# A change to a kernel

A Trainium2 kernel in Tile for eight cores. Each change is traced through the code before it is run; then its result is given, and at the end why.

## The inputs

From the reference program:

~~~python
kernel_name = 'mk_adaln_d1_jaxref_r8_2129ae'
~~~

The reference program's inputs, by name, type and shape, before any split over the cores:

~~~text
L0_attn_x: bfloat16 [32, 256, 128]
L0_attn_conv_w: bfloat16 [4, 1, 128]
L0_attn_conv_b: bfloat16 [128]
L0_attn_Wp: bfloat16 [128, 128]
L0_attn_bp: bfloat16 [128]
L0_attn_Ws: bfloat16 [128, 64]
L0_attn_bs: bfloat16 [64]
L0_attn_A_log: bfloat16 [64]
L0_attn_dt_log: bfloat16 [64]
L0_attn_Wo: bfloat16 [64, 128]
L0_attn_bo: bfloat16 [128]
L0_ffn_Wr: bfloat16 [128, 64]
L0_ffn_br: bfloat16 [64]
L0_ffn_Wup: bfloat16 [64, 128, 32]
L0_ffn_bup: bfloat16 [64, 32]
L0_ffn_Wgate: bfloat16 [64, 128, 32]
L0_ffn_bgate: bfloat16 [64, 32]
L0_ffn_Wdown: bfloat16 [64, 32, 128]
L0_ffn_bdown: bfloat16 [64, 128]
L0_c: bfloat16 [32, 128]
L0_wmod: bfloat16 [128, 768]
~~~

## The kernel

This version passes the check below.

~~~python
from contextlib import ExitStack
import numpy as np
import concourse.bass as bass
from concourse import mybir
from concourse.libnrt import PhysicalAddress
from concourse.replica_groups import get_dma_mask_from_physical, logical_to_physical_core_id
F32 = mybir.dt.float32
BF = mybir.dt.bfloat16
I32 = mybir.dt.int32
AF = mybir.ActivationFunctionType
OP = mybir.AluOpType
AX = mybir.AxisListType
ET = mybir.EngineType
GRID = [-2.2, -1.5, -0.8, -0.5, -0.2, -0.13, -0.075, -0.048,
        -0.015, 0.019, 0.063, 0.2, 0.3, 0.46, 1.0, 1.9]
K = len(GRID)
KV, KP = 9, 1
GROUPS = [list(range(8))]
HALVED = 14
DIRECT = (2, 5, 8, 10)
LNEXP = "natural_log_exp_and_others"
SILU = "silu_and_others"
def input_shard_spec():
    eight = ("core_a", "core_b", "hbm")
    return {"L0_attn_x": (eight, None, None), "L0_c": (eight, None)}
def kernel(tc, ins, outs):
    nc = tc.nc
    V, S, G, T = nc.vector, nc.scalar, nc.gpsimd, nc.tensor
    out = outs[0]
    x = ins["L0_attn_x"]
    with tc.sbuf_pool(name="w", bufs=1) as wp, tc.sbuf_pool(name="rot", bufs=3) as rot, \
            ExitStack() as stack, tc.tile_pool(name="dr", bufs=1, space=bass.MemoryType.DRAM) as dr, \
            tc.manual_schedule(engines={ET.PE, ET.Activation, ET.DVE, ET.Pool, ET.SP}):
        def sb(name, shape, dt=F32):
            return wp.tile(shape, dt, name=name)
        psa = tc.psum_pool(name="psa", bufs=1)
        pools = [psa.__enter__()]
        def bank(name, n=512, dt=F32, tag="a", bufs=7):
            return pools[0].tile([128, n], dt, name=name, tag=tag, bufs=bufs)
        def big(name, x=False):
            if x:
                return pools[2].tile([128, 2, 512], F32, name=name, tag="bigx", bufs=1)
            return pools[1].tile([128, 2, 512], F32, name=name, tag="big", bufs=2)
        def one(name):
            return pools[3].tile([128, 512], F32, name=name, tag="one", bufs=2)
        def small(name, n=512, dt=F32):
            return pools[1].tile([128, n], dt, name=name, tag="sm", bufs=2) if len(pools) > 1 else bank(name, n, dt)
        def row(name):
            return ins[name].rearrange("(o n) -> o n", o=1)
        class Gather:
            def __init__(self, dst):
                self.dst = dst
                self.ctx = tc.collective(replica_groups=GROUPS, shared_outs=[dst], sems=1)
                self.cc = self.ctx.__enter__()
                self.n = 0
            def send(self, dst, src):
                self.cc.remote_dma_broadcast_einops(dst, src, remote_sem=self.cc.sems[0], repeat="R p f -> S p R f")
                self.n += 16
            def wait(self):
                self.cc.wait_inc(self.cc.sems[0], self.n, acquire=[self.dst])
                self.ctx.__exit__(None, None, None)
        y, a = nc.sync, nc.scalar
        rowsA = sb("rowsA", [16, 128], BF)
        V.memset(rowsA[:], 0.0)
        epst = sb("epst", [128, 1])
        V.memset(epst[:], 1e-5)
        xs = sb("xs", [128, 4, 2, 128], BF)
        rowsB = sb("rowsB", [32, 128], BF)
        rowsC = sb("rowsC", [4, 128], BF)
        wmod = sb("wmod", [128, 768], BF)
        wpj = sb("wpj", [128, 2, 64], BF)
        ws = sb("ws", [128, 64], BF)
        wo2 = sb("wo2", [128, 128], BF)
        wr = sb("wr", [128, 64], BF)
        br1 = sb("br1", [1, 64], BF)
        bob = sb("bob", [1, 128], BF)
        bdn = sb("bdn", [128, 128], BF)
        wup = sb("wup", [128, 16, 4, 32], BF)
        wgt = sb("wgt", [128, 16, 4, 32], BF)
        wdn = sb("wdn", [128, 16, 128], BF)
        for half, eng in ((0, y), (1, a)):
            eng.dma_start(out=xs[:, 2 * half:2 * half + 2].rearrange("p b j d -> p b (j d)"),
                          in_=x[2 * half:2 * half + 2].rearrange("b (p j) d -> p b (j d)", j=2))
        a.dma_start(out=rowsC[:], in_=ins["L0_c"][:, :])
        S.preload_act_table_set(LNEXP)
        y.dma_start(out=wmod[:], in_=ins["L0_wmod"][:, :])
        y.dma_start(out=rowsA[0:4, :], in_=ins["L0_attn_conv_w"].rearrange("k o d -> (k o) d"))
        y.dma_start(out=rowsA[4:5, :], in_=row("L0_attn_conv_b"))
        y.dma_start(out=rowsA[5:7, 0:64], in_=ins["L0_attn_bp"].rearrange("(c n) -> c n", c=2))
        y.dma_start(out=rowsA[7:8, 0:64], in_=row("L0_attn_bs"))
        y.dma_start(out=rowsA[8:9, 0:64], in_=row("L0_attn_A_log"))
        y.dma_start(out=rowsA[9:10, 0:64], in_=row("L0_attn_dt_log"))
        y.dma_start(out=wpj[:], in_=ins["L0_attn_Wp"].rearrange("d (c n) -> d c n", c=2))
        y.dma_start(out=ws[:], in_=ins["L0_attn_Ws"][:, :])
        y.dma_start(out=wo2[0:64, :], in_=ins["L0_attn_Wo"][:, :])
        y.dma_start(out=wo2[64:128, :], in_=ins["L0_attn_Wo"][:, :])
        y.dma_start(out=bob[:], in_=row("L0_attn_bo"))
        y.dma_start(out=br1[:], in_=row("L0_ffn_br"))
        y.dma_start(out=wr[:], in_=ins["L0_ffn_Wr"][:, :])
        y.dma_start(out=rowsB[0:16, :].rearrange("g (e h) -> g e h", e=4), in_=ins["L0_ffn_bup"].rearrange("(e g) h -> g e h", e=4))
        y.dma_start(out=rowsB[16:32, :].rearrange("g (e h) -> g e h", e=4), in_=ins["L0_ffn_bgate"].rearrange("(e g) h -> g e h", e=4))
        for e in range(4):
            sl = slice(e * 16, e * 16 + 16)
            y.dma_start(out=wup[:, :, e, :], in_=ins["L0_ffn_Wup"][sl].rearrange("g d h -> d g h"))
            y.dma_start(out=wgt[:, :, e, :], in_=ins["L0_ffn_Wgate"][sl].rearrange("g d h -> d g h"))
        for e in range(4):
            y.dma_start(out=wdn[e * 32:e * 32 + 32], in_=ins["L0_ffn_Wdown"][e * 16:e * 16 + 16].rearrange("g h d -> h g d"))
        for h in range(2):
            y.dma_start(out=bdn[h * 64:h * 64 + 64, :], in_=ins["L0_ffn_bdown"][:, :])
        iot = sb("iot", [128, 128], I32)
        G.iota(iot[:], [[1, 128]], base=128, channel_multiplier=-1)
        ones1 = sb("ones1", [1, 512], BF)
        G.memset(ones1[:], 1.0)
        warm = sb("warm", [128, 512], BF)
        G.memset(warm[:], 0.0)
        hT = sb("hT", [128, 4, 260], BF)
        G.memset(hT[:, :, 0:3], 0.0)
        addc = sb("addc", [128, 24])
        G.memset(addc[:], 0.0)
        G.memset(addc[:, 4:8], 1.0)
        G.memset(addc[:, 12:16], 1.0)
        onesf = sb("onesf", [128, 128])
        G.memset(onesf[:], 1.0)
        identb = sb("identb", [128, 128], BF)
        V.tensor_scalar(identb[:], iot[:], 128.0, None, OP.is_equal)
        m64 = sb("m64", [128, 128], I32)
        V.tensor_single_scalar(m64[:], iot[:], 63, OP.bitwise_and)
        hsum = sb("hsum", [128, 128], F32)
        V.tensor_scalar(hsum[:], m64[:], 0.0, None, OP.is_equal)
        identf = sb("identf", [128, 128], F32)
        V.tensor_scalar(identf[:], iot[:], 128.0, None, OP.is_equal)
        def ln_stats(mv, st, src):
            for i in range(4):
                V.bn_stats(st[:, i, :], src(i))
            for i in range(4):
                V.bn_aggr(mv[:, i, :], st[:, i, :])
        def ln_rs(rs, mv):
            S.activation(rs[:], mv[:, :, 1], AF.Ln, bias=epst[:, 0:1])
            S.activation(rs[:], rs[:], AF.Exp, scale=-0.5)
        def ln_nm(nm, mv, rs):
            V.scalar_tensor_tensor(nm[:], mv[:, :, 0], -1.0, rs[:], OP.mult, OP.mult)
        L = {}
        for n, k in (("a", 8), ("b0", 4), ("b1", 4)):
            L[n] = (sb("mv" + n, [128, k, 2]), sb("st" + n, [128, k, 6]), sb("rs" + n, [128, k]), sb("nm" + n, [128, k]))
        wps = bank("wps", tag="heat", bufs=1)
        def heat(n):
            for i in range(n):
                T.matmul(wps[:], lhsT=warm[:, 0:128], rhs=warm[:], start=True, stop=True)
        def bn(mv, st, src):
            for i in range(4):
                V.bn_stats(st[:, i, :], src(i))
        def aggr(mv, st):
            for i in range(4):
                V.bn_aggr(mv[:, i, :], st[:, i, :])
        mv, st, rs, nm = L["a"]
        heat(5)
        cpc = small("cpc", 4, BF)
        T.transpose(cpc[:, 0:4], rowsC[:], identb[0:4, 0:4])
        cT = sb("cT", [128, 4])
        sil = sb("sil", [128, 4])
        for i in range(8):
            V.bn_stats(st[:, i, :], xs[:, i // 2, i % 2, :])
            if i == 6:
                V.tensor_copy(cT[:], cpc[:, 0:4])
        S.activation(sil[:], cT[:], AF.Exp, scale=-1.0)
        for i in range(8):
            V.bn_aggr(mv[:, i, :], st[:, i, :])
        ln_rs(rs, mv)
        V.tensor_scalar(sil[:], sil[:], 1.0, None, OP.add)
        V.reciprocal(sil[:], sil[:])
        V.tensor_tensor(sil[:], sil[:], cT[:], OP.mult)
        ln_nm(nm, mv, rs)
        wmf = sb("wmf", [128, 768])
        for i in range(3):
            G.tensor_copy(wmf[:, i * 256:i * 256 + 256], wmod[:, i * 256:i * 256 + 256])
        mps = small("mps", 24)
        order = (0, 1, 3, 4, 2, 5)
        def modmm(js):
            for j in js:
                q = order[j]
                T.matmul(mps[:, 4 * j:4 * j + 4], lhsT=wmf[:, q * 128:(q + 1) * 128], rhs=sil[:], start=True, stop=True)
        heat(4)
        modmm((0, 1))
        modc = sb("modc", [128, 24])
        xh = sb("xh", [128, 8, 128], BF)
        ptA = [bank(f"ptA{i}", 512, BF) for i in range(2)]
        def norm(eng, dst, src, rs, nm, i):
            if eng is S:
                S.activation(dst, src, AF.Identity, scale=rs[:, i:i + 1], bias=nm[:, i:i + 1])
            else:
                eng.tensor_scalar(dst, src, rs[:, i:i + 1], nm[:, i:i + 1], OP.mult, OP.add)
        for i in range(8):
            norm((V, S, V, G)[i % 4], xh[:, i, :], xs[:, i // 2, i % 2, :], rs, nm, i)
        V.tensor_tensor(modc[:, 0:8], mps[:, 0:8], addc[:, 0:8], OP.add)
        def tA(i):
            b = i // 2
            T.transpose(ptA[b % 2][:, (b // 2) * 256 + (i % 2) * 128:(b // 2) * 256 + (i % 2) * 128 + 128],
                        xh[:, i, :], identb[:])
        heat(1)
        for i in range(4):
            tA(i)
        heat(1)
        cpa = small("cpa", 16, BF)
        T.transpose(cpa[:, 0:16], rowsA[:], identb[0:16, 0:16])
        for i in range(4, 8):
            tA(i)
        mpg = small("mpg", 16)
        def modmm2(js):
            for j in js:
                T.matmul(mpg[:, 4 * j - 8:4 * j - 4], lhsT=wmf[:, order[j] * 128:(order[j] + 1) * 128], rhs=sil[:], start=True, stop=True)
        modmm2((4, 5))
        cols = sb("cols", [128, 16])
        V.tensor_copy(cols[:], cpa[:, 0:16])
        wpk = sb("wpk", [128, 4, 2, 64], BF)
        cbcol = sb("cbcol", [128, 1], BF)
        for k in (0, 1):
            G.tensor_scalar(wpk[:, k], wpj[:], cols[:, k:k + 1], 0.0, OP.mult, OP.add)
        V.tensor_copy(cbcol[:], cols[:, 4:5])
        for k in (2, 3):
            V.tensor_scalar(wpk[:, k], wpj[:], cols[:, k:k + 1], None, OP.mult)
        for b in range(4):
            src = ptA[b % 2][:, (b // 2) * 256:(b // 2) * 256 + 256].rearrange("d (j p) -> d p j", j=2)
            dst = hT[:, b, 3:259].rearrange("d (p j) -> d p j", j=2)
            if b % 2 == 0:
                S.activation(dst, src, AF.Identity, scale=modc[:, 4 + b:5 + b], bias=modc[:, b:b + 1])
            else:
                V.tensor_scalar(dst, src, modc[:, 4 + b:5 + b], modc[:, b:b + 1], OP.mult, OP.add)
        S.preload_act_table_set("softplus")
        gcl = sb("gcl", [128, 8])
        gtm = sb("gtm", [128, 8])
        pB = [small("pB"), small("pC")]
        pU = small("pU")
        def proj(dst, w, k0, kn):
            for half in range(2):
                for k in range(kn):
                    T.matmul(dst[half * 64:half * 64 + 64], lhsT=w(k),
                             rhs=hT[:, 2 * half:2 * half + 2, k0 + k:k0 + k + 256],
                             start=(k == 0), stop=(k == kn - 1))
        bps = small("bps", 7)
        T.matmul(bps[:, 0:5], lhsT=hsum[:], rhs=cols[:, 5:10], start=True, stop=True)
        for c in range(2):
            for half in range(2):
                T.matmul(bps[half * 64:half * 64 + 64, 5 + c:6 + c], lhsT=wpj[:, c, :], rhs=cbcol[:], start=True, stop=True)
        heat(1)
        proj(pB[0][:], lambda k: wpk[:, k, 0, :], 0, 4)
        proj(pU[:], lambda k: ws[:], 3, 1)
        V.tensor_copy(modc[:, 16:24], mpg[:, 8:16])
        vec = sb("vec", [128, 7])
        V.tensor_copy(vec[:], bps[:, 0:7])
        V.tensor_scalar(gtm[:], modc[:, 16:24], 0.0, 2.0, OP.is_ge, OP.mult)
        V.scalar_tensor_tensor(gcl[:], modc[:, 16:24], -1.0, modc[:, 16:24], OP.mult, OP.max)
        bcv = sb("bcv", [128, 2])
        V.tensor_tensor(bcv[:], vec[:, 5:7], vec[:, 0:2], OP.add)
        V.tensor_scalar(gcl[:], gcl[:], 0.25, None, OP.max)
        V.scalar_tensor_tensor(gcl[:], gtm[:], -1.0, gcl[:], OP.add, OP.mult)
        dg = sb("dg", [128, 4, 128])
        for b in range(4):
            (G if b < 2 else V).tensor_scalar(dg[:, b, :], identf[:], gcl[:, b:b + 1], 0.0, OP.mult, OP.add)
        gps = small("gps")
        for b in range(4):
            T.matmul(gps[:, b * 128:(b + 1) * 128], lhsT=onesf[:], rhs=dg[:, b, :], start=True, stop=True)
        proj(pB[1][:], lambda k: wpk[:, k, 1, :], 0, 4)
        modmm2((2, 3))
        spl = sb("spl", [128, 2])
        S.activation(spl[:], vec[:, 3:5], AF.Softplus)
        dec = sb("dec", [128, 1])
        V.tensor_tensor(dec[:], spl[:, 0:1], spl[:, 1:2], OP.mult)
        V.tensor_scalar(dec[:], dec[:], -1.0, 1.0, OP.mult, OP.add)
        d0 = rot.tile([128, 512], F32, name="d0", tag="tA", bufs=9)
        V.tensor_scalar(d0[:], warm[:], dec[:, 0:1], None, OP.add)
        V.memset(d0[:, 256:257], 0.0)
        spB = rot.tile([128, 512], F32, name="spB", tag="tA", bufs=9)
        S.activation(spB[:], pB[0][:], AF.Softplus, bias=bcv[:, 0:1])
        gab = sb("gab", [128, 512])
        S.preload_act_table_set(SILU)
        S.copy(gab[:], gps[:])
        d1 = rot.tile([128, 512], F32, name="d1", tag="tA", bufs=9)
        V.scalar_tensor_tensor(d1[:], pU[:], vec[:, 2:3], spB[:], OP.add, OP.mult)
        stt = rot.tile([128, 512], F32, name="stt", tag="tA", bufs=9)
        V.tensor_tensor_scan(stt[:], d0[:], d1[:], 0.0, OP.mult, OP.add)
        thC = rot.tile([128, 512], F32, name="thC", tag="tA", bufs=9)
        S.activation(thC[:], pB[1][:], AF.Tanh, bias=bcv[:, 1:2])
        S.preload_act_table_set(LNEXP)
        wob = sb("wob", [128, 2, 128], BF)
        for half in range(2):
            hs = slice(half * 64, half * 64 + 64)
            V.scalar_tensor_tensor(wob[hs], wo2[hs, :].unsqueeze(1).to_broadcast([64, 2, 128]), spl[hs, 1:2],
                                   gab[hs, half * 256:half * 256 + 256].rearrange("p (b d) -> p b d", b=2),
                                   OP.mult, OP.mult)
        gbo = sb("gbo", [1, 4, 128], BF)
        G.tensor_tensor(gbo[:], gab[0:1, :].rearrange("p (b d) -> p b d", b=4),
                        bob[:].unsqueeze(1).to_broadcast([1, 4, 128]), OP.mult)
        yT = sb("yT", [128, 512], BF)
        V.tensor_tensor(yT[:], stt[:], thC[:], OP.mult)
        V.tensor_tensor(modc[:, 8:16], mpg[:, 0:8], addc[:, 8:16], OP.add)
        cpb = small("cpb", 32, BF)
        T.transpose(cpb[:, 0:32], rowsB[:], identb[0:32, 0:32])
        bug = sb("bug", [128, 32])
        heat(3)
        pidx = sb("pidx", [128, 1], I32)
        G.iota(pidx[:], [[0, 1]], base=0, channel_multiplier=1)
        jcol = sb("jcol", [128, 1])
        G.tensor_scalar(jcol[:], pidx[:], 64.0, 1.0, OP.is_ge, OP.mult)
        sgn = sb("sgn", [128, 1])
        G.tensor_scalar(sgn[:], jcol[:], 2.0, -1.0, OP.mult, OP.add)
        dcol = sb("dcol", [128, 128])
        G.tensor_scalar(dcol[:], hsum[:], sgn[:, 0:1], 0.0, OP.mult, OP.add)
        eye2 = sb("eye2", [128, 64])
        G.tensor_copy(eye2[:], hsum[:, 0:64])
        hcol = sb("hcol", [128, 2], BF)
        G.memset(hcol[:, 0:1], 1.0)
        G.memset(hcol[:, 1:2], -0.5)
        c256 = sb("c256", [1, 16], BF)
        G.memset(c256[:], 256.0)
        gf = sb("gf", [128, K])
        for i in range(K):
            G.memset(gf[:, i:i + 1], float(np.exp(GRID[i])) / 8.0)
        grid = sb("grid", [128, K + 2])
        G.memset(grid[:, 0:1], 0.0)
        G.memset(grid[:, K + 1:K + 2], 1.0)
        cd = sb("cd", [128, 2 * K + 3])
        G.memset(cd[:, 0:1], 4096.0)
        G.memset(cd[:, K + 1:K + 2], 0.0)
        V.tensor_copy(bug[:], cpb[:, 0:32])
        iota32 = sb("iota32", [128, 32])
        G.iota(iota32[:], [[1, 32]], base=1, channel_multiplier=0, allow_small_or_imprecise_dtypes=True)
        ones64 = sb("ones64", [128, 1], BF)
        G.memset(ones64[:], 1.0)
        pa = [small(f"pa{i}") for i in range(2)]
        x2 = sb("x2", [128, 2, 512])
        for half in range(2):
            T.matmul(pa[half][:], lhsT=ones1[:, 0:128],
                     rhs=gbo[:, 2 * half:2 * half + 2, :].unsqueeze(2).to_broadcast([1, 2, 2, 128]), start=True, stop=False)
        for half in range(2):
            hs = slice(half * 64, half * 64 + 64)
            for i in range(4):
                b, j = 2 * half + i // 2, i % 2
                lhs = yT[hs, (b % 2) * 256:(b % 2) * 256 + 256].rearrange("n (p j) -> n j p", j=2)[:, j, :]
                T.matmul(pa[half][:, i * 128:(i + 1) * 128], lhsT=lhs, rhs=wob[hs, b % 2, :], start=False, stop=(i == 3))
        xh2 = sb("xh2", [128, 8, 128], BF)
        h2T = sb("h2T", [128, 8, 128], BF)
        ptB, lg = {}, {}
        esb = sb("esb", [128, 4, 2, 64])
        psm = sb("psm", [128, 4, 2, 64])
        mx = sb("mx", [128, 2, 4])
        sme = sb("sme", [128, 2, 4])
        def resid(half):
            V.tensor_tensor(x2[:, half, :], pa[half][:], xs[:, 2 * half:2 * half + 2].rearrange("p b j d -> p (b j d)"), OP.add)
        def src2(half):
            return lambda i: x2[:, half, i * 128:(i + 1) * 128]
        def norm2(half):
            mv, st, rs, nm = L[f"b{half}"]
            ln_nm(nm, mv, rs)
            for bb in range(2):
                ptB[half, bb] = small(f"ptB{half}{bb}", 256, BF)
            for i in range(4):
                s = 4 * half + i
                norm((V, S, G, V)[i], xh2[:, s, :], src2(half)(i), rs, nm, i)
                T.transpose(ptB[half, i // 2][:, (i % 2) * 128:(i % 2) * 128 + 128], xh2[:, s, :], identb[:])
        def mod2(half, bb):
            b = 2 * half + bb
            dst = h2T[:, 2 * b:2 * b + 2, :].rearrange("d j p -> d (j p)")
            src = ptB[half, bb][:]
            if bb == 1 and half == 0:
                S.activation(dst, src, AF.Identity, scale=modc[:, 12 + b:13 + b], bias=modc[:, 8 + b:9 + b])
            else:
                V.tensor_scalar(dst, src, modc[:, 12 + b:13 + b], modc[:, 8 + b:9 + b], OP.mult, OP.add)
        def bias(half):
            lg[half] = small(f"lg{half}", 256)
            T.matmul(lg[half][:], lhsT=ones1[:, 0:128], rhs=br1[:].unsqueeze(1).to_broadcast([1, 4, 64]), start=True, stop=False)
        def logits(half):
            for i in range(4):
                T.matmul(lg[half][:, i * 64:(i + 1) * 64], lhsT=h2T[:, 4 * half + i, :], rhs=wr[:], start=False, stop=(i == 3))
        def maxes(half):
            V.tensor_reduce(mx[:, half], lg[half][:].rearrange("p (k e) -> p k e", k=4), AX.X, OP.max, negate=True)
        def exps(half):
            for i in range(4):
                S.activation(esb[:, i, half, :], lg[half][:, i * 64:(i + 1) * 64], AF.Exp, bias=mx[:, half, i:i + 1],
                             accum_out=sme[:, half, i:i + 1])
        def softmax(half):
            if half:
                V.reciprocal(sme[:, half], sme[:, half])
            V.tensor_tensor(psm[:, :, half, :], esb[:, :, half, :],
                            sme[:, half].unsqueeze(2).to_broadcast([128, 4, 64]), OP.mult)
        hh = sb("hh", [128, 16, 1024], BF)
        sua = [None] * 16
        h2f = h2T[:].rearrange("d s p -> d (s p)")
        acts = []
        for i in range(HALVED):
            acts += [[(k, i, t) for t in range(2)] for k in ("s" if i in DIRECT else "sp")]
        for t in range(2):
            acts += [[(k, i, t) for k in "sp"] for i in range(HALVED, 16)]
        dves = [(i, t) for i in DIRECT for t in range(2)]
        apend, vpend, filling, gts = [], [], [], {}
        def fill(units, x=False):
            if units is not None:
                filling.append((units, big("p" + units[0][0] + str(units[0][1]), x), [0, 1], x))
            units, p, todo, x = filling[0]
            n = todo.pop(0)
            k, i, t = units[n]
            T.matmul(p[:, n], lhsT=(wup if k == "s" else wgt)[:, i].rearrange("d e h -> d (e h)"),
                     rhs=h2f[:, t * 512:(t + 1) * 512], start=True, stop=True)
            if not todo:
                filling.pop(0)
                apend.append((units, p, x))
        def v_mm():
            i, t = dves.pop(0)
            p = one(f"pv{i}{t}")
            T.matmul(p[:], lhsT=wgt[:, i].rearrange("d e h -> d (e h)"), rhs=h2f[:, t * 512:(t + 1) * 512],
                     start=True, stop=True)
            vpend.append((i, t, p))
        def act(k, i, sl, src):
            if k == "s":
                if sua[i] is None:
                    sua[i] = rot.tile([128, 1024], BF, name=f"su{i}", tag="su", bufs=10)
                S.activation(sua[i][:, sl], src, AF.Silu, bias=bug[:, i:i + 1])
            else:
                if i not in gts:
                    gts[i] = rot.tile([128, 1024], BF, name="gt", bufs=4)
                S.activation(gts[i][:, sl], src, AF.Identity, bias=bug[:, 16 + i:17 + i])
        def cut(ts):
            return slice(ts[0] * 512, ts[-1] * 512 + 512)
        def a_ev():
            units, p, x = apend.pop(0)
            if units[0][0] == units[1][0]:
                act(units[0][0], units[0][1], cut((0, 1)), p[:].rearrange("p t n -> p (t n)"))
            else:
                for n, (k, i, t) in enumerate(units):
                    act(k, i, cut((t,)), p[:, n])
            return units, x
        def v_ev():
            i, t, p = vpend.pop(0)
            V.scalar_tensor_tensor(hh[:, i, cut((t,))], p[:], bug[:, 16 + i:17 + i], sua[i][:, cut((t,))], OP.add, OP.mult)
        def p_mul(eng, i, ts):
            eng.tensor_tensor(hh[:, i, cut(ts)], gts[i][:, cut(ts)], sua[i][:, cut(ts)], OP.mult)
        DA, DV, DH, DP, LAT = 1.0, 0.667, 0.605, 2.08, 0.1
        INF = 1e9
        now = {"A": 0.0, "V": 0.0, "G": 0.0, "T": 0.0}
        lim = {"A": -INF, "V": -INF, "G": -INF, "T": -INF}
        dpe, vfrom = [0.43], [INF]
        afill, vfill, vslot, slots = [], [], [], [(0.0, False), (0.0, False), (0.0, True)]
        sdone, gdone, gtt, hdone = {}, {}, {}, {}
        hleft, dleft, fxt = [], [], {}
        started, left, hms, accs = {}, {0: 8, 1: 8}, {}, {}
        hooks, ddone = [], {}
        def run(**limits):
            lim.update(limits)
            while True:
                cand = []
                def offer(t, prio, e, dur, c, x=None):
                    t = max(t, now[e])
                    if t + (dur if e in "VG" else 0.0) < lim[e]:
                        cand.append((t, prio, e, dur, c, x))
                if apend:
                    offer(afill[0] + LAT, 0, "A", DA if apend[0][0][0][0] == apend[0][0][1][0] else 1.14, "A")
                if vpend:
                    offer(max(vfill[0], sdone[vpend[0][:2]]) + LAT, 0.3, "V", DV, "V")
                if gtt:
                    i = min(gtt)
                    n = 0.5 * len(i[1])
                    if i[0] < 13 and now["V"] < INF:
                        offer(gtt[i] + LAT, 0, "G", DP * n, "P", i)
                    late = [i for i in gtt if i[0] >= 13]
                    for i in late:
                        offer(gtt[i] + LAT, 0.6 if i[1] == (1,) else 0.2 + 0.001 * i[0], "V", DH * 0.5 * len(i[1]) + 0.03, "Q", i)
                    i = max(gtt)
                    if not late and now["V"] + DH < max(now["G"], gtt[i]) + DP and (len(gtt) > 1 or now["G"] > now["V"] + 0.5):
                        offer(gtt[i] + LAT, 0.2, "V", DH + 0.03, "Q", i)
                if now["T"] >= vfrom[0] and any(x for t, x in slots):
                    t = [t for t, x in slots if x][0]
                    slots.remove((t, True))
                    psx.__exit__(None, None, None)
                    pools.append(stack.enter_context(tc.psum_pool(name="psy", bufs=2, reuse_waits="tile")))
                    vslot.extend([t, t])
                    vfrom[0] = INF
                if dves and vslot and dves[0] in sdone:
                    offer(max(vslot[0], sdone[dves[0]] - 0.5) + LAT, 0, "T", dpe[0], "v")
                if filling:
                    offer(now["T"], 0, "T", dpe[0], "f")
                elif slots and acts:
                    offer(min(slots)[0] + LAT, 1, "T", dpe[0], "f", acts)
                rd = [(max(gdone[2 * q, h], gdone[2 * q + 1, h], fxt[h, q // 2] - LAT) + LAT, h, q) for h, q in hleft
                      if (2 * q, h) in gdone and (2 * q + 1, h) in gdone]
                if rd:
                    t, h, q = min(rd, key=lambda r: (max(r[0], now["V"]), r[1], r[2]))
                    offer(t, 0.4 + 0.4 * h, "V", DH, "H", (h, q, V))
                    if not any(i[0] < 13 for i in gtt):
                        t, h, q = max(rd, key=lambda r: (-max(r[0], now["G"]), r[1], r[2]))
                        if max(t, now["G"]) + DP < now["V"] + (len(hleft) - 1) * DH + 0.3 * len(gtt):
                            offer(t, 2, "G", DP, "H", (h, q, G))
                dd = [(hdone[x] + LAT, x) for x in dleft if x in hdone]
                if dd:
                    t, x = min(dd, key=lambda r: (max(r[0], now["T"]), r[1]))
                    offer(t, 2, "T", 2 * dpe[0], "D", x)
                if not cand:
                    return
                t, _, e, dur, c, x = min(cand, key=lambda r: r[:2])
                end = now[e] = t + dur
                if c == "A":
                    units, sx = a_ev()
                    afill.pop(0)
                    slots.append((end, sx))
                    for n, (k, i, u) in enumerate(units):
                        at = end if n or units[0][0] == units[1][0] else t + 0.57
                        if k == "s":
                            sdone[i, u] = at
                        else:
                            gtt[i, (0, 1) if units[0][0] == k else (u,)] = at
                elif c == "V":
                    u = vpend[0][:2]
                    v_ev()
                    vfill.pop(0)
                    vslot.append(end)
                    gdone[u] = end
                elif c == "v":
                    v_mm()
                    vslot.pop(0)
                    vfill.append(end)
                elif c in "PQ":
                    p_mul(G if c == "P" else V, *x)
                    del gtt[x]
                    for u in x[1]:
                        gdone[x[0], u] = end
                elif c == "f":
                    if x is not None:
                        slots.sort()
                        fill(x.pop(0), slots.pop(0)[1])
                    else:
                        fill(None)
                        afill.append(end)
                elif c == "H":
                    hm(*x)
                    hleft.remove(x[:2])
                    hdone[x[:2]] = end
                else:
                    down(*x)
                    dleft.remove(x)
                    ddone[x[0]] = end
                for f in list(hooks):
                    if f():
                        hooks.remove(f)
        def busy(e, t, dur):
            now[e] = max(now[e], t) + dur
        ev1 = sb("ev1", [128, 8, 1])
        ex1 = Gather(ev1[:])
        (mv0, st0, rs0, nm0), (mv1, st1, rs1, nm1) = L["b0"], L["b1"]
        resid(0)
        bn(mv0, st0, src2(0))
        aggr(mv0, st0)
        ln_rs(rs0, mv0)
        resid(1)
        heat(4)
        bias(0)
        norm2(0)
        bn(mv1, st1, src2(1))
        mod2(0, 1)
        mod2(0, 0)
        aggr(mv1, st1)
        ln_rs(rs1, mv1)
        logits(0)
        heat(2)
        bias(1)
        maxes(0)
        norm2(1)
        exps(0)
        mod2(1, 0)
        mod2(1, 1)
        logits(1)
        m8 = sb("m8", [128, 2, 8])
        pz = sb("pz", [128, 64])
        V.max(m8[:, 0, :], esb[:, 0, 0, :])
        V.match_replace(pz[:], m8[:, 0, :], esb[:, 0, 0, :], -1.0)
        maxes(1)
        exps(1)
        V.reciprocal(sme[:, 0], sme[:, 0])
        V.max(m8[:, 1, :], pz[:])
        p16 = sb("p16", [128, 1])
        V.tensor_tensor(p16[:], m8[:, 1, 7:8], sme[:, 0, 0:1], OP.mult)
        q1 = small("q1", 1)
        T.matmul(q1[:], lhsT=onesf[:], rhs=p16[:], start=True, stop=True)
        softmax(0)
        vl = sb("vl", [128, 1])
        V.tensor_scalar(vl[:], q1[:], 1.0 / 128.0, None, OP.mult)
        ex1.send(ev1[:], vl[:])
        ex1.wait()
        S.preload_act_table_set(SILU)
        softmax(1)
        psa.__exit__(None, None, None)
        pools.append(stack.enter_context(tc.psum_pool(name="psb", bufs=2, reuse_waits="tile")))
        psx = tc.psum_pool(name="psx", bufs=1, reuse_waits="tile")
        pools.append(psx.__enter__())
        vb = sb("vb", [128, 1])
        V.tensor_reduce(vb[:], ev1[:].rearrange("p r f -> p (r f)"), AX.X, OP.add)
        V.tensor_scalar(grid[:, 1:K + 1], gf[:], vb[:, 0:1], 0.9999999, OP.mult, OP.min)
        ev2 = sb("ev2", [128, 8, K])
        ex2 = Gather(ev2[:])
        now.update(A=34.5, V=34.9, G=35.5, T=28.8)
        run(T=31.5)
        cl = small("cl")
        src = psm[:].rearrange("p k h e -> p (k h e)")
        kinds = [V] * KV + [G] * KP + [S] * (K - KV - KP)
        for i in sorted(range(K), key=lambda i: (0.4 * i if kinds[i] is V else 1.4 * (i - KV + 1) if kinds[i] is G else 0.62 * (i - KV - KP + 1))):
            eng = kinds[i]
            mk = rot.tile([128, 4, 128], BF, name="mk" + ("S" if eng is S else "V"), tag="mk" + ("S" if eng is S else "V"), bufs=6)
            dst = mk[:].rearrange("p k m -> p (k m)")
            if eng is S:
                S.activation(dst, src, AF.Sign, bias=grid[:, i + 1:i + 2], scale=-1.0)
            else:
                eng.tensor_scalar(dst, src, grid[:, i + 1:i + 2], 1.0, OP.is_ge, OP.mult)
            for k in range(4):
                T.matmul(cl[:, i:i + 1], lhsT=mk[:, k, :], rhs=hcol[:, 1:2] if eng is S else hcol[:, 0:1],
                         start=(k == 0), stop=(k == 3 and eng is not S))
            if eng is S:
                T.matmul(cl[:, i:i + 1], lhsT=ones1[:, 0:128], rhs=c256[:, 0:1], start=False, stop=True)
        cls = sb("cls", [128, K])
        V.tensor_copy(cls[:], cl[:, 0:K])
        ex2.send(ev2[:], cls[:])
        ex2.wait()
        now["T"] = 35.0
        pp = small("pp", 512)
        for k in range(4):
            T.transpose(pp[:, k * 128:(k + 1) * 128], psm[:, k].rearrange("p h e -> p (h e)"), identf[:])
        now["T"] = 35.9
        P = sb("P", [128, 512])
        ptot = sb("ptot", [128, 1])
        V.tensor_scalar(P[:], pp[:], 1.0, None, OP.mult, OP.add, accum_out=ptot[:])
        N1 = K + 1
        dvg = sb("dvg", [128, N1])
        V.tensor_tensor(dvg[:], grid[:, 1:N1 + 1], grid[:, 0:N1], OP.subtract)
        run(A=38.5, T=36.85, G=40.0)
        csx = cd[:, 0:K + 2]
        V.tensor_reduce(csx[:, 1:K + 1], ev2[:].rearrange("p r f -> p f r"), AX.X, OP.add)
        V.scalar_tensor_tensor(cd[:, K + 2:2 * K + 3], csx[:, 0:N1], 2.0 ** -11, csx[:, 1:N1 + 1], OP.add, OP.subtract)
        q3 = small("q3", 4 * N1 + 2)
        T.matmul(q3[:, 0:2 * N1 + 1], lhsT=onesf[:], rhs=cd[:], start=True, stop=True)
        T.matmul(q3[:, 2 * N1 + 1:4 * N1 + 2], lhsT=hsum[:], rhs=cd[:], start=True, stop=True)
        ctv, dct = q3[:, 0:N1], q3[:, N1 + 1:2 * N1 + 1]
        cev, dce = q3[:, 2 * N1 + 1:3 * N1 + 1], q3[:, 3 * N1 + 2:4 * N1 + 2]
        ev3 = sb("ev3", [128, 8, 2, 10])
        ex3 = Gather(ev3[:])
        now["T"] = 38.1
        run(A=39.9, T=40.3, G=42.2)
        rct = sb("rct", [128, N1])
        V.reciprocal(rct[:], dct)
        ft = sb("ft", [128, N1])
        V.scalar_tensor_tensor(ft[:], ctv, -131072.0, rct[:], OP.add, OP.mult)
        rce = sb("rce", [128, N1])
        V.reciprocal(rce[:], dce)
        V.tensor_scalar(ft[:], ft[:], 0.0, 1.0, OP.max, OP.min)
        cv = sb("cv", [128, 1])
        V.scalar_tensor_tensor(ft[:], ft[:], 1.0, dce, OP.mult, OP.mult, accum_out=cv[:])
        k0 = sb("k0", [128, 1])
        V.tensor_scalar(k0[:], cv[:], -1.0 / 64.0, 127.5 + 8388608.0, OP.mult, OP.add)
        V.tensor_scalar(k0[:], k0[:], 8388608.0, 64.0, OP.subtract, OP.mult)
        ca = sb("ca", [128, N1])
        V.tensor_scalar(ca[:], cev, k0[:, 0:1], None, OP.subtract)
        fu = sb("fu", [128, 2, N1])
        V.scalar_tensor_tensor(fu[:, 0, :], ca[:], 16.0, rce[:], OP.add, OP.mult)
        V.scalar_tensor_tensor(fu[:, 1, :], ca[:], -48.0, rce[:], OP.add, OP.mult)
        V.tensor_scalar(fu[:], fu[:], 0.0, 1.0, OP.max, OP.min)
        u2 = sb("u2", [128, 2])
        for j in range(2):
            V.scalar_tensor_tensor(fu[:, j, :], fu[:, j, :], 1.0, dvg[:], OP.mult, OP.mult, accum_out=u2[:, j:j + 1])
        q5 = small("q5", 1)
        T.matmul(q5[:], lhsT=onesf[:], rhs=k0[:], start=True, stop=True)
        now["A"] = 41.9
        now["T"] = 40.9
        ls = sb("ls", [128, 2, 10])
        for j in range(2):
            mk = rot.tile([128, 512], F32, name="mk", bufs=2)
            V.scalar_tensor_tensor(mk[:], P[:], u2[:, j:j + 1], P[:], OP.is_lt, OP.mult, accum_out=ls[:, j, 9:10])
            V.max(ls[:, j, 0:8], mk[:])
            scr = rot.tile([128, 512], BF, name="scrA", bufs=2)
            S.activation(scr[:], P[:], AF.Sign, bias=u2[:, j:j + 1], scale=-1.0, accum_out=ls[:, j, 8:9])
            V.tensor_tensor(ls[:, j, 9:10], ptot[:], ls[:, j, 9:10], OP.subtract)
        for j in range(2):
            for h in range(2):
                ex3.send(ev3[j * 64:j * 64 + 64, :, h, :], ls[h * 64:h * 64 + 64, j, :])
        ex3.wait()
        sumF = sb("sumF", [128, 1])
        V.tensor_scalar(sumF[:], q5[:], 1.0 / 128.0, None, OP.mult)
        kj = sb("kj", [128, 1])
        V.scalar_tensor_tensor(kj[:], jcol[:], 64.0, k0[:], OP.mult, OP.add)
        now["V"] = 43.4
        busy("G", 43.8, 0.2)
        run(A=47.5, T=47.2, G=50.0, V=44.8)
        ev3f = ev3[:].rearrange("p r h f -> p (r h) f")
        srt = sb("srt", [128, 32])
        cand = sb("cand", [128, 16, 8])
        V.max(srt[:, 0:8], ev3f[:, :, 0:8])
        V.match_replace(cand[:], srt[:, 0:8], ev3f[:, :, 0:8], -1.0)
        agg = sb("agg", [128, 2])
        V.tensor_reduce(agg[:], ev3f[:, :, 8:10].rearrange("p a f -> p f a"), AX.X, OP.add)
        V.max(srt[:, 8:16], cand[:])
        cu = sb("cu", [128, 1])
        V.tensor_scalar(cu[:], agg[:, 0:1], -0.5, 4096.0, OP.mult, OP.add)
        V.match_replace(cand[:], srt[:, 8:16], cand[:], -1.0)
        rr = sb("rr", [128, 1])
        V.tensor_tensor(rr[:], kj[:], cu[:], OP.subtract)
        spre = agg[:, 1:2]
        V.max(srt[:, 16:24], cand[:])
        V.tensor_scalar(rr[:], rr[:], 0.0, 32.0, OP.max, OP.min)
        dpre = sb("dpre", [128, 64])
        V.tensor_scalar(dpre[:], dcol[:, 0:64], spre, None, OP.mult)
        V.match_replace(cand[:], srt[:, 16:24], cand[:], -1.0)
        rz = sb("rz", [128, 1])
        V.tensor_scalar(rz[:], rr[:], 0.5, 2.0, OP.is_lt, OP.mult)
        V.max(srt[:, 24:32], cand[:])
        junk = sb("junk", [128, 32])
        sl32 = sb("sl32", [128, 1])
        V.scalar_tensor_tensor(junk[:], iota32[:], rr[:, 0:1], srt[:], OP.is_le, OP.mult, accum_out=sl32[:])
        junk2 = sb("junk2", [128, 32])
        tht = sb("tht", [128, 1])
        V.scalar_tensor_tensor(junk2[:], iota32[:], rr[:, 0:1], srt[:], OP.is_equal, OP.mult, accum_out=tht[:])
        sd = sb("sd", [128, 64])
        V.scalar_tensor_tensor(sd[:], dcol[:, 0:64], sl32[:, 0:1], dpre[:], OP.mult, OP.add)
        q6 = small("q6", 64)
        vfrom[0] = 48.4
        T.matmul(q6[:], lhsT=onesf[:], rhs=sd[:], start=True, stop=True)
        V.scalar_tensor_tensor(tht[:], tht[:], 1.0 - 2.0 ** -22, rz[:], OP.mult, OP.add)
        th2 = sb("th2", [128, 2])
        V.tensor_tensor(th2[:, 1:2], tht[:], jcol[:], OP.mult)
        V.tensor_tensor(th2[:, 0:1], tht[:], th2[:, 1:2], OP.subtract)
        now["T"] = 48.3
        run(A=47.9, T=47.9)
        q7 = small("q7", 2)
        T.matmul(q7[:], lhsT=hsum[:], rhs=th2[:], start=True, stop=True)
        now["T"] = 48.5
        run(A=50.0, T=50.2)
        gj = sb("gj", [128, 64])
        ng = sb("ng", [128, 1])
        gcol = sb("gcol", [128, 1])
        V.scalar_tensor_tensor(gj[:], q6[:], 1.0, eye2[:], OP.mult, OP.mult, accum_out=gcol[:])
        V.tensor_scalar(gj[:], q6[:], gcol[:, 0:1], None, OP.is_gt, OP.add, accum_out=ng[:])
        tq = sb("tq", [128, 2])
        V.tensor_copy(tq[:], q7[:, 0:2])
        V.tensor_tensor(tq[:, 1:2], tq[:, 1:2], tq[:, 0:1], OP.subtract)
        se = sb("se", [128, 1])
        V.tensor_scalar(se[:], ng[:], sumF[:, 0:1], 2048.0, OP.add, OP.is_lt)
        th = sb("th", [128, 1])
        V.scalar_tensor_tensor(th[:], se[:], tq[:, 1:2], tq[:, 0:1], OP.mult, OP.add)
        fsT = sb("fsT", [128, 512], BF)
        V.scalar_tensor_tensor(fsT[:], P[:], th[:, 0:1], P[:], OP.is_ge, OP.mult)
        fsd = dr.tile([128, 512], BF, name="fsd")
        fxa = sb("fxa", [128, 2, 16, 512], BF)
        y.dma_start(out=fsd[:], in_=fsT[:])
        for g in range(4):
            y.dma_start(out=fxa[:, 0, g, :], in_=fsT[g:49 + g:16, :].unsqueeze(1).to_broadcast([4, 32, 512]))
        for h in range(2):
            for q in range(1 - h, 4):
                sl = slice(4 * q, 4 * q + 4)
                y.dma_start(out=fxa[:, h, sl, :],
                            in_=fsd[h * 64:h * 64 + 64].rearrange("(e g) t -> e g t", e=4)[:, sl].rearrange("e g t -> e (g t)")
                            .unsqueeze(1).to_broadcast([4, 32, 2048]))
        rinv = sb("rinv", [128, 8])
        full = sb("full", [128, 4, 8, 256], BF)
        tail = tc.collective(replica_groups=GROUPS, shared_outs=[full[:]], sems=4)
        tcc = tail.__enter__()
        def phys(arm, rank):
            return logical_to_physical_core_id(arm.logical - arm.logical % 8 + rank, arm.node_id_4)
        def to_rank0(b, src):
            for arm in tc.SwitchCoreId([ET.Pool, ET.SP]):
                masks = [get_dma_mask_from_physical(phys(arm, r), phys(arm, 0)) for r in range(8)]
                rank = arm.logical % 8
                to = PhysicalAddress.from_phys(phys(arm, 0), node_id=arm.node_id_4)
                tcc.remote_dma(full[:, b, rank], src, remote_sem=tcc.sems[b], pid=to.pnc, routing_id=to.rid,
                               dma_engine_mask=masks[rank])
                if rank == 0:
                    tcc.wait_inc(tcc.sems[b], sum(bin(m).count("1") for m in masks), acquire=[full[:, b]])
                    y.dma_start(out=ov[:, :, b], in_=full[:, b])
        ov = out.rearrange("(r b) (p j) d -> p r b (j d)", b=4, j=2)
        def hm(h, q, eng):
            hms[h, q] = rot.tile([128, 2, 512], BF, name="hm", tag="tA", bufs=9)
            eng.tensor_tensor(hms[h, q][:], hh[:, 2 * q:2 * q + 2, h * 512:(h + 1) * 512], fxa[:, h, 2 * q:2 * q + 2, :], OP.mult)
        def down(h, q):
            hs = slice(h * 64, h * 64 + 64)
            if h not in started:
                started[h] = True
                accs[h] = small(f"acc{h}")
                T.matmul(accs[h][:], lhsT=bdn[hs, :], rhs=fsT[hs, :], start=True, stop=False)
            left[h] -= 1
            for t in range(2):
                T.matmul(accs[h][:], lhsT=wdn[:, 2 * q + t, :], rhs=hms[h, q][:, t], start=False, stop=(left[h] == 0 and t == 1))
        def rows(h):
            hs = slice(h * 64, h * 64 + 64)
            rsp = pools[1].tile([128, 4], F32, name=f"rsp{h}", tag="sm", bufs=2)
            for k in range(4):
                T.matmul(rsp[:, k:k + 1], lhsT=fsT[hs, k * 128:k * 128 + 128], rhs=ones64[hs, :], start=True, stop=True)
            V.tensor_scalar(rinv[:, 4 * h:4 * h + 4], rsp[:, 0:4], 1e-6, None, OP.add)
        yb, pt, ob = {}, {}, {}
        def finish_a(h):
            yb[h] = sb(f"yb{h}", [128, 512], BF)
            ob[h] = sb(f"ob{h}", [128, 512], BF)
            for bb in range(2):
                sl = slice(bb * 256, bb * 256 + 256)
                g_ = gcl[:, 4 + 2 * h + bb:5 + 2 * h + bb]
                if h and bb:
                    V.tensor_scalar(yb[h][:, sl], accs[h][:, sl], g_, None, OP.mult)
                else:
                    S.activation(yb[h][:, sl], accs[h][:, sl], AF.Identity, scale=g_)
        def finish_t(h):
            p = small(f"pt{h}", 512, BF) if h == 0 else None
            for bb in range(2):
                pt[h, bb] = p[:, bb * 256:bb * 256 + 256] if h == 0 else big(f"pt{h}{bb}")[:, 0, 0:128].bitcast(BF)
                for k in range(2):
                    T.transpose(pt[h, bb][:, k * 128:k * 128 + 128], yb[h][:, bb * 256 + k * 128:bb * 256 + k * 128 + 128], identb[:])
        def finish_b(h):
            for bb in range(2):
                for k in range(2):
                    i = 2 * bb + k
                    ks = slice(i * 128, (i + 1) * 128)
                    V.scalar_tensor_tensor(ob[h][:, ks], pt[h, bb][:, k * 128:k * 128 + 128],
                                           rinv[:, 4 * h + i:4 * h + i + 1], x2[:, h, ks], OP.mult, OP.add)
                to_rank0(2 * h + bb, ob[h][:, bb * 256:bb * 256 + 256])
        def prep():
            if now["V"] < 50.8:
                return False
            rows(0)
            rows(1)
            V.reciprocal(rinv[:], rinv[:])
            busy("V", 0.0, 0.4)
            return True
        def close_a(h):
            def f():
                if left[h] == 0:
                    finish_a(h)
                    busy("A", ddone[h] + LAT, 0.72)
                    return True
            return f
        def close_t(h):
            def f():
                if left[h] == 0 and (now["T"] >= ddone[h] + 0.95 or not dleft):
                    finish_t(h)
                    busy("T", ddone[h] + 0.95, 0.3)
                    return True
            return f
        def dleft_t(h):
            return (h, 0) not in pt
        def close_b(h):
            def f():
                if left[h] == 0 and (now["V"] >= ddone[h] + 1.4 or not hleft) and not dleft_t(h):
                    finish_b(h)
                    busy("V", ddone[h] + 1.4, 1.1)
                    return True
            return f
        hleft += [(h, q) for h in range(2) for q in range(8)]
        dleft += hleft
        fxt.update({(h, c): 52.9 + 1.59 * (4 * h + c + 1) for h in range(2) for c in range(4)})
        hooks += [prep, close_a(0), close_t(0), close_b(0), close_a(1), close_t(1), close_b(1)]
        dpe[0] = 0.27
        now["V"] = 50.2
        run(A=INF, T=INF, V=INF, G=INF)
        assert not hooks
        tail.__exit__(None, None, None)
~~~

## The check

Each version is built for the chip and then run in the instruction-level simulator with its race detector on. The run must end, and the outputs must be finite and agree with the reference within bounds. A version can fail by a data race, a semaphore race, a deadlock, NaN or inf, wrong values, a read of memory that it has not written, or a refusal by the build. The simulator fills memory that was never written with NaN and refuses most reads of bytes that still belong to an earlier tile. Tile gives a tile its slot at its first write; tiles of one tag take their slots in the order in which the code first writes them, while other ready work may be reordered; a deadlock over slots is found when the kernel is built.

## Change 1, to the kernel above

~~~diff
--- before.py
+++ after.py
@@ -16,7 +16,7 @@
 K = len(GRID)
 KV, KP = 9, 1
 GROUPS = [list(range(8))]
-HALVED = 14
+HALVED = 11
 DIRECT = (2, 5, 8, 10)
 LNEXP = "natural_log_exp_and_others"
 SILU = "silu_and_others"
@@ -383,7 +383,7 @@
             V.tensor_tensor(psm[:, :, half, :], esb[:, :, half, :],
                             sme[:, half].unsqueeze(2).to_broadcast([128, 4, 64]), OP.mult)
         hh = sb("hh", [128, 16, 1024], BF)
-        sua = [None] * 16
+        sua = {}
         h2f = h2T[:].rearrange("d s p -> d (s p)")
         acts = []
         for i in range(HALVED):
@@ -410,14 +410,22 @@
                      start=True, stop=True)
             vpend.append((i, t, p))
         def act(k, i, sl, src):
+            t0, n = sl.start, sl.stop - sl.start
             if k == "s":
-                if sua[i] is None:
-                    sua[i] = rot.tile([128, 1024], BF, name=f"su{i}", tag="su", bufs=10)
-                S.activation(sua[i][:, sl], src, AF.Silu, bias=bug[:, i:i + 1])
+                p = rot.tile([128, 1024], BF, name=f"su{i}", tag="su", bufs=10) if n == 1024 else \
+                    rot.tile([128, 512], BF, name=f"su{i}", tag="mkV", bufs=6)
+                S.activation(p[:], src, AF.Silu, bias=bug[:, i:i + 1])
+                put = sua
             else:
-                if i not in gts:
-                    gts[i] = rot.tile([128, 1024], BF, name="gt", bufs=4)
-                S.activation(gts[i][:, sl], src, AF.Identity, bias=bug[:, 16 + i:17 + i])
+                p = rot.tile([128, 1024], BF, name="gt", bufs=4) if n == 1024 else \
+                    rot.tile([128, 512], BF, name="gt", tag="mkS", bufs=6)
+                S.activation(p[:], src, AF.Identity, bias=bug[:, 16 + i:17 + i])
+                put = gts
+            for t in range(2):
+                if t0 <= t * 512 < sl.stop:
+                    put[i, t] = p[:, t * 512 - t0:t * 512 - t0 + 512]
+            if n == 1024:
+                put[i] = p[:]
         def cut(ts):
             return slice(ts[0] * 512, ts[-1] * 512 + 512)
         def a_ev():
@@ -430,9 +438,10 @@
             return units, x
         def v_ev():
             i, t, p = vpend.pop(0)
-            V.scalar_tensor_tensor(hh[:, i, cut((t,))], p[:], bug[:, 16 + i:17 + i], sua[i][:, cut((t,))], OP.add, OP.mult)
+            V.scalar_tensor_tensor(hh[:, i, cut((t,))], p[:], bug[:, 16 + i:17 + i], sua[i, t], OP.add, OP.mult)
         def p_mul(eng, i, ts):
-            eng.tensor_tensor(hh[:, i, cut(ts)], gts[i][:, cut(ts)], sua[i][:, cut(ts)], OP.mult)
+            key = i if len(ts) == 2 else (i, ts[0])
+            eng.tensor_tensor(hh[:, i, cut(ts)], gts[key], sua[key], OP.mult)
         DA, DV, DH, DP, LAT = 1.0, 0.667, 0.605, 2.08, 0.1
         INF = 1e9
         now = {"A": 0.0, "V": 0.0, "G": 0.0, "T": 0.0}
~~~

### Trace

1. The diff, hunk by hunk.
 - `HALVED = 14` becomes 11. This changes the list `acts`, and with it the number and width of the activation outputs.
 - `sua = [None] * 16` becomes `sua = {}`, with keys `i` and `(i, t)`.
 - `act` allocates a new tile on each call. Width 1024 uses tag `su` (bufs 10) or the name `gt` (bufs 4). Width 512 uses tags `mkV` and `mkS` (bufs 6 each), which the count loop also uses.
 - `v_ev` reads `sua[i, t]`.
 - `p_mul` reads `gts[key]` and `sua[key]`, with key `i` or `(i, ts[0])`.
 No semaphore, DMA or PSUM tag is edited.

2. The list `acts`. For i = 0..10, i in (2, 5, 8, 10) gives one "s" unit pair and the other seven give an "s" and a "p" pair: 4 + 14 = 18 full entries. Then t = 0 and t = 1 each give `[("s",i,t),("p",i,t)]` for i = 11..15: 10 mixed entries. Does any `DIRECT` index fall into the mixed part, which would compute its gate twice? The largest is 10, below `HALVED`, so none does. Every (k, i, t) outside `DIRECT` gates appears once, and the direct gates come from `dves`.

3. Keys at first, middle and last trips.
 - Entry 0: `a_ev` calls `act("s", 0, slice(0,1024), src)`. t0 = 0 and n = 1024, so `put[0,0] = p[:, 0:512]`, `put[0,1] = p[:, 512:1024]`, `put[0] = p[:]`.
 - Entry ("s",10): `sua[10,0]` and `sua[10,1]` are set, which is what `v_ev` reads after `dves[0] in sdone`.
 - Entry (11, t=1): slice(512,1024), n = 512. Only t = 1 satisfies `t0 <= t * 512 < sl.stop`, giving `p[:, 0:512]` under (11,1).
 - Last entry (15,1): the same form.
 Does `gtt` carry matching keys? `(0, 1) if units[0][0] == k else (u,)`: a full "p" entry gives (0,1), so `p_mul` takes key `i`, which n == 1024 stored. A mixed entry starts with "s" and k is "p", so the key is (u,) and `(i, u)` is used, set for both dictionaries by the same `a_ev`. No key is missing, and no reader looks at the wrong half.

4. Shapes and operands. The full source is `p[:].rearrange("p t n -> p (t n)")`, [128,1024], into `p[:]` [128,1024]. The mixed source is `p[:, n]`, [128,512], into [128,512]. `p_mul` with `cut((t,))` writes [128,512] of `hh` from two [128,512] SBUF tiles. Engines are unchanged: ScalarE reads PSUM, and GpSimd sees SBUF only, as the Trainium skill requires when it says GpSimd cannot touch PSUM. All operands start at partition 0, so the different-quadrant VectorE hazard does not arise. Every byte of each half tile is written before its reads, so no NaN enters.

5. Space. The `mk` tiles are [128,4,128] bf16, 1024 bytes per partition; a half tile [128,512] bf16 is also 1024. The tags keep bufs 6, and `su` and `gt` keep their size and count. There is no growth, so a refusal for space is closed.

6. Slots of `mkV` and `mkS`. The count loop allocates 9 + 1 = 10 `mkV` and 6 `mkS` tiles, read by the `cl` matmuls written directly after each. When are the half tiles written? ScalarE's model clock gives four entries from 34.5, two from 38.5, six from 41.9 and two from 47.9: fourteen by the last `run`. Entries 9s, 9p and 10s are done near 54.9, so every half comes in the final `run`, long after the count loop in code order. The old `mk` readers therefore precede them, and Tile makes each first write wait for the release.

7. Could the ten halves deadlock on six slots? `run` does not model these slots. Half number n needs the slot of n−6, which the multiply of n−6 frees. Halves become ready from near 56.0 on, at least 1.14 apart. (11,0) is offered to G at 56.14, after 9p has held G from about 54.0 to 56.08, and ends near 57.2; (12,0) runs to about 58.3. Indices 13..15 go to V with `DH * 0.5 + 0.03`, about 0.33 each, at a priority number below that of `hm`. (11,1) and (12,1) go to G near 61.9 and 63.1. So about two halves are live at once, and the multiply of n−6 is emitted several entries before half n.

8. Even so, could real timing, unlike the model's, close a cycle? Each engine's order is fixed by emission. The multiply freeing the slot is emitted before the waiting activation and depends on instructions emitted earlier still, so the wait points backwards. Slow hardware time delays it but cannot make a cycle.

9. Slots of `su` and `gt`. `su` now has 11 tiles over 10 slots, so only su10 must wait, on su0, whose multiply was emitted near 36.6. The direct tiles su2, su5 and su8 stay live until their late `v_ev` but are not the ones needed. `gt` has seven tiles, 0, 1, 3, 4, 6, 7, 9, over four slots. 6p needs the slot of 0p, 7p that of 1p, and 9p that of 3p. Those multiplies are emitted near 36.6, 38.7 and 43.4, before the writers at 46.9, 49.9 and 52.9. This closes.

10. Overwrites. A half tile in a `mkV` slot that V or G wrote before is now written by ScalarE, and V or G reads it. These are different tiles of one tag, and the release depends on all accessors. The stored values are access patterns of the tile itself, so their reads are recorded. No unordered pair appears.

11. Downstream of the new split. `hm(h, q)` needs `gdone` for both rows at half h. For q = 5, row 10 comes from `v_ev` with (10, t) and row 11 from (11,(t,)). All 16 rows by two halves receive `gdone`: full ones through `for u in x[1]`, the others singly. So `hleft` and `dleft` empty.

12. Hooks and the `sm` slots. The first possible `hm` is (0,0) at `fxt` 54.49, so `acc0` is allocated before `acc1`, whose chunks start at 60.85. Would `pt0` wait for `acc1` with PE in order? Its slot is either the one left by `rsp1` or that of `acc0`, freed by `finish_a(0)`, emitted first. `prep` fires once V passes 50.8, before those downs. After the last down, `not dleft` and `not hleft` let the remaining hooks run in list order, so `assert not hooks` holds. The `big` tiles of `finish_t(1)` come after every half was evicted.

13. Values. Each half is the same Silu or Identity with the same `bug` columns, and each product lands in the same columns of `hh`. Rounding stays bf16, so the numbers do not move.

14. Weighing. No certain fault was met. The riskiest new access is the ScalarE write of a half into `mkV`/`mkS` at the seventh and later halves. It is closed by `p_mul` of n−6 being emitted earlier, since `if i[0] < 13` and `late` drain each half within about one entry. The remaining doubt is the hand-traced scheduler clock. The forecast is that the version passes.

Verdict before the run: it passes the check (chance of passing: 89 in 100).

### Result

The version passed the check.

## Why change 1 passed

A near version deadlocked:

~~~text
concourse.bass_interp.DeadlockException: Deadlock detected!
Tile gt_975 (needed by I-976, InstActivation from kernel.py::420) is waiting for a slot of tag 'gt' (without tag= or offset=, a tile's tag is its name) of pool 'rot' (bufs=4); all of that tag's slots are held by gt_920, gt_933, gt_943, gt_957.
Tile ps12_986 (needed by I-987, InstMatmult from kernel.py::401) is waiting for a slot of tag 'big' of pool 'psb' (bufs=2); all of that tag's slots are held by ps11_977, ps15_965.
If the tiles on a line above must be live at the same time, raise bufs= for their tag or give some of them another tag.
[cut]
~~~

From that version to this one (the hunks that bear on the fault; one other is left out):

~~~diff
--- before.py
+++ after.py
@@ -411,12 +411,20 @@
             vpend.append((i, t, p))
         def act(k, i, sl, src):
+            t0, n = sl.start, sl.stop - sl.start
             if k == "s":
-                if sua[i] is None:
-                    sua[i] = rot.tile([128, 1024], BF, name=f"su{i}", tag="su", bufs=10)
-                S.activation(sua[i][:, sl], src, AF.Silu, bias=bug[:, i:i + 1])
+                p = rot.tile([128, 1024], BF, name=f"su{i}", tag="su", bufs=10) if n == 1024 else \
+                    rot.tile([128, 512], BF, name=f"su{i}", tag="mkV", bufs=6)
+                S.activation(p[:], src, AF.Silu, bias=bug[:, i:i + 1])
+                put = sua
             else:
-                if i not in gts:
-                    gts[i] = rot.tile([128, 1024], BF, name="gt", bufs=4)
-                S.activation(gts[i][:, sl], src, AF.Identity, bias=bug[:, 16 + i:17 + i])
+                p = rot.tile([128, 1024], BF, name="gt", bufs=4) if n == 1024 else \
+                    rot.tile([128, 512], BF, name="gt", tag="mkS", bufs=6)
+                S.activation(p[:], src, AF.Identity, bias=bug[:, 16 + i:17 + i])
+                put = gts
+            for t in range(2):
+                if t0 <= t * 512 < sl.stop:
+                    put[i, t] = p[:, t * 512 - t0:t * 512 - t0 + 512]
+            if n == 1024:
+                put[i] = p[:]
         def cut(ts):
             return slice(ts[0] * 512, ts[-1] * 512 + 512)
@@ -431,7 +439,8 @@
         def v_ev():
             i, t, p = vpend.pop(0)
-            V.scalar_tensor_tensor(hh[:, i, cut((t,))], p[:], bug[:, 16 + i:17 + i], sua[i][:, cut((t,))], OP.add, OP.mult)
+            V.scalar_tensor_tensor(hh[:, i, cut((t,))], p[:], bug[:, 16 + i:17 + i], sua[i, t], OP.add, OP.mult)
         def p_mul(eng, i, ts):
-            eng.tensor_tensor(hh[:, i, cut(ts)], gts[i][:, cut(ts)], sua[i][:, cut(ts)], OP.mult)
+            key = i if len(ts) == 2 else (i, ts[0])
+            eng.tensor_tensor(hh[:, i, cut(ts)], gts[key], sua[key], OP.mult)
         DA, DV, DH, DP, LAT = 1.0, 0.667, 0.605, 2.08, 0.1
         INF = 1e9
~~~

The risk is the five split indices 11 to 15, whose gate and up halves come from separate activations. In the near version `if i not in gts:` allocates one [128,1024] `gt` tile at the t = 0 half. The t = 1 half comes five entries later, since the loop does all of i = 11..15 for t = 0 first. Five such tiles must therefore be live together, and `bufs=4` gives four.

The message shows this: `gt_975` waits while `gt_920`, `gt_933`, `gt_943` and `gt_957` hold every slot. The two `big` slots are held by `ps15_965` and the later `ps11_977`, the t = 0 entry of index 15 and the t = 1 entry of index 11. The near version therefore also splits from index 11 on, and the waiting activation is the gate of index 15. The four holders are the tiles of i = 11 to 14. Each still has its t = 1 write to come, and a multiply after that; those writes stand behind the waiting activation in ScalarE's order. The `ps12_986` wait on tag `big` is the consequence: the filled banks wait for ScalarE to empty them.

In this version each 512-wide gate call makes its own tile, `rot.tile([128, 512], BF, name="gt", tag="mkS", bufs=6)`, and `key = i if len(ts) == 2 else (i, ts[0])` reads it. One multiply ends its use, and that multiply needs no later entry of `acts`. The 512-wide up halves do the same on tag `mkV`. Wide `gt` tiles now serve only indices 0, 1, 3, 4, 6, 7, 9, each closed by one multiply. With `HALVED = 14` only indices 14 and 15 were split, which four slots could hold.

On a chip. No chip run of this version is shown, and a pass in the simulator leaves that open.

The trace in hindsight. The forecast was right. Steps 7 to 9 decided it: from the seventh on, a half's slot depends only on a multiply emitted earlier, and the seven wide `gt` tiles are freed the same way. The result settles the doubt about the hand-run clock of steps 6 to 9 as far as the slots go.

Step 7 is false in one clause: indices 13..15 do not always go to V "at a priority number below that of `hm`". The code gives their t = 1 halves 0.6, above the 0.4 of `hm` on V for half 0 and, of the `hm` offers on V, below only the 0.8 for half 1. The conclusion stands, because halves seven to ten need only the slots of halves one to four, which are all t = 0. The trace did not name what one shared 1024-wide tile per split index would have done. The clock times in steps 6, 7 and 9 are hand estimates.

To carry over. When more indices are split into two passes, count the tiles that stay live from an index's first half to its second against that tag's `bufs`, or check that each half has its own tile closed by its own multiply.
